# A change to a kernel

A Trainium2 kernel in Tile for eight cores. Each change is traced through the code before it is run; then its result is given, and at the end why.

## The reference

~~~python
import numpy as np
import jax
import jax.numpy as jnp
def _softmax(x, axis=-1):
    return jax.nn.softmax(x, axis=axis)
def _gelu(x):
    return jax.nn.gelu(x, approximate=True)
def _silu(x):
    return jax.nn.silu(x)
def _sigmoid(x):
    return jax.nn.sigmoid(x)
def _layernorm(x, axis=-1, eps=1e-05):
    m = jnp.mean(x, axis=axis, keepdims=True)
    v = jnp.var(x, axis=axis, keepdims=True)
    return (x - m) / jnp.sqrt(v + eps)
def _scatter_add(tgt, idx, src, axis=0):
    return tgt.at[idx].add(src)
def _segment_sum(src, seg, n):
    return jax.ops.segment_sum(src, seg, n)
kernel_name = 'mk_adj_preln_d1_adj_r2_3fd27f'
def setup_float32(seed: int=0):
    np.random.seed(seed)
    _w = jnp.asarray
    def _rec_inputs():
        import jax
        import jax.numpy as jnp
        _gk = jax.random.key(0)
        x = -9.29e-06 + 0.01 * jax.random.normal(jax.random.fold_in(_gk, 1), (8192, 128), jnp.float32)
        _a = jax.random.bernoulli(jax.random.fold_in(_gk, 2), 0.000976562, (8192, 8192))
        _af = _a.astype(jnp.float32)
        adj = _af
        return (x, adj)
    x, adj = _rec_inputs()
    def _L0_gnn_setup():
        import jax, jax.numpy as jnp
        import numpy as np
        N = 2048
        IN_C = 128
        OUT_C = 128
        H = 4
        D = OUT_C // H
        C_CURV = 1.0
        EPS = 1e-15
        MAX_TANH_ARG = 1.0 - 1e-05
        NEG_INF = -1e+30
        def logmap0(x, c):
            sqrt_c = jnp.sqrt(c)
            xn = jnp.maximum(jnp.linalg.norm(x, axis=-1, keepdims=True), EPS)
            arg = jnp.minimum(sqrt_c * xn, MAX_TANH_ARG)
            return jnp.arctanh(arg) * x / (sqrt_c * xn)
        def expmap0(v, c):
            sqrt_c = jnp.sqrt(c)
            vn = jnp.maximum(jnp.linalg.norm(v, axis=-1, keepdims=True), EPS)
            return jnp.tanh(sqrt_c * vn) * v / (sqrt_c * vn)
        key = jax.random.key(0)
        k_x, k_adj, k_w, k_al, k_ar = jax.random.split(key, 5)
        x = 0.01 * jax.random.normal(k_x, (N, IN_C), dtype=jnp.float32)
        adj = (jax.random.uniform(k_adj, (N, N)) < 0.004).astype(jnp.float32)
        lim_w = float(np.sqrt(6.0 / (IN_C + OUT_C)))
        W = jax.random.uniform(k_w, (OUT_C, IN_C), minval=-lim_w, maxval=lim_w, dtype=jnp.float32)
        lim_a = float(np.sqrt(6.0 / (H + D)))
        a_l = jax.random.uniform(k_al, (H, D), minval=-lim_a, maxval=lim_a, dtype=jnp.float32)
        a_r = jax.random.uniform(k_ar, (H, D), minval=-lim_a, maxval=lim_a, dtype=jnp.float32)
        bias = jnp.zeros((OUT_C,), dtype=jnp.float32)
        return {'x': x, 'adj': adj, 'W': W, 'a_l': a_l, 'a_r': a_r, 'bias': bias}
    _L0_gnn_all = _L0_gnn_setup()
    _L0_gnn_in = {k: v for k, v in _L0_gnn_all.items() if k in ('W', 'a_l', 'a_r', 'bias')}
    del _L0_gnn_all
    return {'x': x, 'adj': adj, 'L0_gnn_W': _L0_gnn_in['W'], 'L0_gnn_a_l': _L0_gnn_in['a_l'], 'L0_gnn_a_r': _L0_gnn_in['a_r'], 'L0_gnn_bias': _L0_gnn_in['bias']}
def reference_float32(x, adj, L0_gnn_W, L0_gnn_a_l, L0_gnn_a_r, L0_gnn_bias):
    import jax
    import jax.numpy as jnp
    def _L0_gnn_ref(x, adj, W, a_l, a_r, bias):
        import jax, jax.numpy as jnp
        import numpy as np
        N = 2048
        IN_C = 128
        OUT_C = 128
        H = 4
        D = OUT_C // H
        C_CURV = 1.0
        EPS = 1e-15
        MAX_TANH_ARG = 1.0 - 1e-05
        NEG_INF = -1e+30
        def logmap0(x, c):
            sqrt_c = jnp.sqrt(c)
            xn = jnp.maximum(jnp.linalg.norm(x, axis=-1, keepdims=True), EPS)
            arg = jnp.minimum(sqrt_c * xn, MAX_TANH_ARG)
            return jnp.arctanh(arg) * x / (sqrt_c * xn)
        def expmap0(v, c):
            sqrt_c = jnp.sqrt(c)
            vn = jnp.maximum(jnp.linalg.norm(v, axis=-1, keepdims=True), EPS)
            return jnp.tanh(sqrt_c * vn) * v / (sqrt_c * vn)
        n = x.shape[0]
        x_tan = logmap0(x, C_CURV)
        h = (x_tan @ W.T).reshape(n, H, D)
        e_l = jnp.einsum('nhd,hd->nh', h, a_l)
        e_r = jnp.einsum('nhd,hd->nh', h, a_r)
        logits = e_l[:, None, :] + e_r[None, :, :]
        logits = jax.nn.leaky_relu(logits, negative_slope=0.2)
        adj_hat = adj + jnp.eye(n, dtype=adj.dtype)
        mask = (adj_hat > 0)[:, :, None]
        logits = jnp.where(mask, logits, NEG_INF)
        attn = jax.nn.softmax(logits, axis=1)
        out = jnp.einsum('ijh,jhd->ihd', attn, h).reshape(n, -1)
        out = out + bias
        out = jax.nn.silu(out)
        return expmap0(out, C_CURV)
    h = jnp.maximum(_layernorm(x, axis=-1), 0.0)
    x = x + _L0_gnn_ref(h, adj, L0_gnn_W, L0_gnn_a_l, L0_gnn_a_r, L0_gnn_bias)
    return x
_drawn_inputs = setup_float32
def setup_float32(seed=0):
    import zlib
    import numpy as np
    out = dict(_drawn_inputs(seed))
    spreads = {'L0_gnn_bias': (0.0, 0.1)}
    factors = {}
    for name, (base, spread) in spreads.items():
        noise = np.random.default_rng([zlib.crc32(name.encode()), seed]).standard_normal(out[name].shape)
        drawn = base * np.exp(spread * noise) if base else spread * noise
        out[name] = jnp.asarray(drawn.astype(out[name].dtype))
    for name, factor in factors.items():
        out[name] = (out[name] * factor).astype(out[name].dtype)
    return out
def setup_inputs():
    return {k: jnp.asarray(v).astype(jnp.bfloat16) for k, v in setup_float32(0).items()}
def reference(**inputs):
    out = reference_float32(**{k: v.astype(jnp.float32) for k, v in inputs.items()})
    return jax.tree.map(lambda v: v.astype(jnp.bfloat16), out)
~~~

## The kernel

This version passes the check below.

~~~python
import ml_dtypes
import numpy as np
import concourse.bass as bass
import concourse.tile as tile
from concourse import mybir
BF = mybir.dt.bfloat16
F32 = mybir.dt.float32
I32 = mybir.dt.int32
U16 = mybir.dt.uint16
ALU = mybir.AluOpType
ACTF = mybir.ActivationFunctionType
AX = mybir.AxisListType
N = 8192
NT = 8
S = 8
NE = 124
BOUNDS = [0, 52, 103, 154, 205, 256]
NC_ = 56
F = 16
PW = 22
RAW0 = 135 * 256
SIGN_EXP = -8388608
NPIECE = 4
def input_shard_spec():
    ax = ("core_a", "core_b", "hbm")
    return {"x": (ax, None), "adj": (ax, None)}
def _consts():
    p = np.arange(128)
    o = {}
    o["ident"] = np.eye(128)
    P = np.zeros((128, 128))
    for h in range(4):
        for d in range(32):
            P[h * 32 + d, d * 4 + h] = 1.0
    o["perm"] = P
    o["noti"] = 1.0 - np.eye(128)
    o["us"] = (p[:, None] < p[None, :]) * 1.0
    sel = (p[:, None] % 16 == p[None, :] % 16) * 1.0
    o["sel0"] = sel * (p[None, :] < 64)
    o["sel1"] = sel * (p[None, :] >= 64)
    o["dm"] = np.eye(128) - np.eye(128, k=1)
    o["iota"] = np.tile(p, (128, 1))
    o["blk"] = (p[:, None] // 16 == np.arange(8)[None, :]) * 1.0
    o["iota9"] = np.tile(np.arange(9), (128, 1))
    o["iotap"] = p[:, None]
    o["headm"] = (p[:, None] // 32 == np.arange(4)[None, :]) * 1.0
    o["pw"] = np.tile(2.0 ** (np.arange(16) + 8), (128, 1))
    o["bmask"] = np.tile((p[:, None] // 64 == np.arange(8)[None, :] // 4) * 1.0, (1, 2))
    off, c = {}, 0
    for k, v in o.items():
        off[k] = (c, c + v.shape[1])
        c += v.shape[1]
    return np.concatenate(list(o.values()), axis=1).astype(ml_dtypes.bfloat16), off
def kernel(tc, ins, outs):
    nc = tc.nc
    x, adj = ins["x"], ins["adj"]
    W, a_l, a_r, bias = ins["L0_gnn_W"], ins["L0_gnn_a_l"], ins["L0_gnn_a_r"], ins["L0_gnn_bias"]
    out = outs[0]
    cpack, coff = _consts()
    ncol = cpack.shape[1]
    jj_np = np.arange(512)[None, :] % 256
    group = [list(range(8))]
    with (
        tc.sbuf_pool(name="adjp", bufs=4) as apool,
        tc.sbuf_pool(name="const", bufs=1) as cpool,
        tc.sbuf_pool(name="work", bufs=2) as pool,
        tc.sbuf_pool(name="small", bufs=3) as sp,
        tc.psum_pool(name="pv", bufs=2) as pv,
        tc.psum_pool(name="pt", bufs=2) as pt,
        tc.psum_pool(name="pm", bufs=2) as pm,
        tc.psum_pool(name="pa", bufs=1) as pa,
    ):
        pid = nc.vector.partition_id()
        xp = cpool.tile([128, NT, 128], BF, name="xp")
        xv = x.rearrange("(t p) c -> p t c", p=128)
        nc.sync.dma_start(out=xp[:, 0:4, :], in_=xv[:, 0:4, :])
        nc.sync.dma_start(out=xp[:, 4:8, :], in_=xv[:, 4:8, :])
        lnw = cpool.tile([1, 1], F32, name="lnw")
        nc.vector.memset(lnw[:], 1.0)
        nc.scalar.activation(lnw[:], lnw[:], ACTF.Ln)
        cst = cpool.tile([128, ncol], BF, name="cst")
        nc.scalar.dma_start(out=cst[:], in_=nc.inline_tensor(cpack, name="cpack")[:, :])
        Wsb = cpool.tile([128, 128], BF, name="Wsb")
        nc.scalar.dma_start(out=Wsb[:], in_=W[:, :])
        alr = cpool.tile([128, 2], BF, name="alr")
        nc.scalar.dma_start(out=alr[:, 0:1], in_=a_r.rearrange("h (d o) -> (h d) o", o=1))
        nc.scalar.dma_start(out=alr[:, 1:2], in_=a_l.rearrange("h (d o) -> (h d) o", o=1))
        row = cpool.tile([1, 640], BF, name="row")
        nc.scalar.dma_start(out=row[:, 0:512], in_=nc.inline_tensor(jj_np.astype(ml_dtypes.bfloat16), name="jjrow")[:, :])
        nc.scalar.dma_start(out=row[:, 512:640], in_=bias.rearrange("(o c) -> o c", o=1))
        At = []
        dmas = []
        for t in range(NT):
            A = apool.tile([128, 2, NPIECE, 4096 // NPIECE], BF, name="A")
            src = adj.rearrange("(p t) n -> t p n", t=NT)[t].rearrange("p (e q f) -> p e q f", e=2, q=NPIECE)
            for q in range(NPIECE):
                d = nc.sync.dma_start(out=A[:, :, q, :], in_=src[:, :, q, :])
                if 3 <= len(dmas) < 20:
                    tc.add_manual_dep(d.ins, dmas[-3].ins.name, mybir.DependencyInfo(
                        mybir.DependencyClass.Sync, mybir.DependencyReason.DATA))
                dmas.append(d)
            At.append(A)
            if t == 3:
                xo = cpool.tile([128, NT, 128], BF, name="xo")
                nc.sync.dma_start(out=xo[:], in_=x.rearrange("(p t) c -> p t c", t=NT))
        def C(name):
            lo, hi = coff[name]
            return cst[:, lo:hi]
        ident, perm = C("ident"), C("perm")
        flo, fhi = coff["sel0"][0], coff["iotap"][1]
        cf = cpool.tile([128, fhi - flo], F32, name="cf")
        def CF(name):
            lo, hi = coff[name]
            return cf[:, lo - flo:hi - flo]
        ones = cpool.tile([1, 128], BF, name="ones")
        nc.vector.memset(ones[:], 1.0)
        b255 = cpool.tile([128, 2], F32, name="b255")
        nc.gpsimd.memset(b255[:, 0:1], -255.5)
        nc.gpsimd.memset(b255[:, 1:2], -float(RAW0))
        b21 = cpool.tile([128, 1], F32, name="b21")
        nc.gpsimd.memset(b21[:], 21.0)
        epsb = cpool.tile([128, 1], F32, name="epsb")
        nc.gpsimd.memset(epsb[:], 1e-5)
        nhalf = cpool.tile([128, 4], F32, name="nhalf")
        nc.gpsimd.memset(nhalf[:], -0.5)
        half = cpool.tile([128, NT], F32, name="half")
        nc.gpsimd.memset(half[:], 0.5)
        wk = cpool.tile([128, 16, 128], BF, name="wk")
        for k in range(16):
            nc.scalar.mul(wk[:, k, :], ident, float(2.0 ** (k + 8)))
        nc.scalar.copy(cf[:], cst[:, flo:fhi])
        alrf = cpool.tile([128, 2], F32, name="alrf")
        nc.vector.tensor_copy(alrf[:], alr[:])
        pax = cpool.tile([128, 136], BF, name="pax")
        nc.vector.tensor_copy(pax[:, 0:128], perm)
        nc.vector.tensor_scalar(pax[:, 128:132], C("headm"), alrf[:, 0:1], None, op0=ALU.mult)
        nc.vector.tensor_scalar(pax[:, 132:136], C("headm"), alrf[:, 1:2], None, op0=ALU.mult)
        wtp = pa.tile([128, 136], F32, name="wtp", tag="acc")
        nc.tensor.matmul(wtp[:], Wsb[:], pax[:], start=True, stop=True)
        WTX = cpool.tile([128, 136], BF, name="WTX")
        nc.scalar.copy(WTX[:], wtp[:])
        stats = cpool.tile([128, NT, 6], F32, name="stats")
        mv = cpool.tile([128, NT, 2], F32, name="mv")
        r0 = cpool.tile([128, NT, 128], BF, name="r0")
        sqj = cpool.tile([128, 2, 128], F32, name="sqj")
        qs = cpool.tile([128, NT], F32, name="qs")
        rs = cpool.tile([128, NT], F32, name="rs")
        xt = cpool.tile([128, NT, 128], BF, name="xt")
        xtT = cpool.tile([128, NT * 128], BF, name="xtT")
        mine = cpool.tile([64, NT * 128, 2], BF, name="mine")
        tab = cpool.tile([128, 8, NT * 128 * 2], BF, name="tab")
        with tc.high_priority():
            for g in range(2):
                ts = range(g * 4, g * 4 + 4)
                gs = slice(g * 4, g * 4 + 4)
                for t in ts:
                    nc.vector.bn_stats(stats[:, t, :], xp[:, t, :])
                    nc.vector.bn_aggr(mv[:, t, :], stats[:, t, :])
                    nc.vector.tensor_scalar(r0[:, t, :], xp[:, t, :], mv[:, t, 0:1], 0.0, op0=ALU.subtract, op1=ALU.max)
                    nc.scalar.activation(sqj[:, t % 2, :], r0[:, t, :], ACTF.Square, accum_out=qs[:, t:t + 1])
                q, ve = qs[:, gs], rs[:, gs]
                nc.vector.tensor_scalar(ve, mv[:, gs, 1], 1e-5, None, op0=ALU.add)
                nc.gpsimd.tensor_tensor(ve, ve, nhalf[:], op=ALU.pow)
                wv = sp.tile([128, 4], F32, name="wv")
                nc.vector.tensor_tensor(wv[:], ve, ve, op=ALU.mult)
                nc.vector.scalar_tensor_tensor(wv[:], q, 1e-25, wv[:], op0=ALU.max, op1=ALU.mult)
                th_ = sp.tile([128, 4], F32, name="th_")
                nc.gpsimd.tensor_tensor(th_[:], wv[:], nhalf[:], op=ALU.pow)
                arg = sp.tile([128, 4], F32, name="arg")
                nc.vector.tensor_tensor(arg[:], wv[:], th_[:], op=ALU.mult)
                nc.vector.tensor_scalar(arg[:], arg[:], 1.0 - 1e-5, None, op0=ALU.min)
                den = sp.tile([128, 4], F32, name="den")
                nc.vector.tensor_scalar(den[:], arg[:], -1.0, 1.0, op0=ALU.mult, op1=ALU.add)
                nc.vector.reciprocal(den[:], den[:])
                yv = sp.tile([128, 4], F32, name="yv")
                nc.vector.scalar_tensor_tensor(yv[:], arg[:], 2.0, den[:], op0=ALU.mult, op1=ALU.mult)
                uv = sp.tile([128, 4], F32, name="uv")
                nc.vector.tensor_scalar(uv[:], yv[:], 1.0, None, op0=ALU.add)
                lnu = sp.tile([128, 4], F32, name="lnu")
                nc.scalar.activation(lnu[:], uv[:], ACTF.Ln)
                um = sp.tile([128, 4], F32, name="um")
                nc.vector.tensor_scalar(um[:], uv[:], -1.0, 1e-30, op0=ALU.add, op1=ALU.max)
                nc.vector.reciprocal(um[:], um[:])
                nc.vector.scalar_tensor_tensor(yv[:], yv[:], 0.5, um[:], op0=ALU.mult, op1=ALU.mult)
                nc.vector.tensor_tensor(th_[:], th_[:], ve, op=ALU.mult)
                nc.vector.tensor_tensor(yv[:], yv[:], th_[:], op=ALU.mult)
                sc = sp.tile([128, 4], F32, name="sc")
                nc.vector.tensor_tensor(sc[:], lnu[:], yv[:], op=ALU.mult)
                for t in ts:
                    nc.vector.tensor_scalar(xt[:, t, :], r0[:, t, :], sc[:, t - g * 4:t - g * 4 + 1], None, op0=ALU.mult)
                tpx = pt.tile([128, 512], BF, name="tpx", tag="tp")
                for t in ts:
                    nc.tensor.transpose(tpx[:, (t - g * 4) * 128:(t - g * 4 + 1) * 128], xt[:, t, :], ident)
                cs = slice(g * 512, g * 512 + 512)
                nc.scalar.copy(xtT[:, cs], tpx[:])
                hp = pa.tile([128, 512], F32, name="hp", tag="acc")
                nc.tensor.matmul(hp[:], WTX[:, 0:128], xtT[:, cs], start=True, stop=True)
                nc.scalar.copy(mine[:, cs, 0], hp[0:64, :])
                nc.vector.tensor_copy(mine[:, cs, 1], hp[64:128, :])
        with tc.collective(replica_groups=group, shared_outs=[tab[:]], sems=2) as cc:
            for g in range(2):
                cc.remote_dma_broadcast_einops(tab[0:64, :, g * 1024:(g + 1) * 1024],
                                               mine[:, g * 512:(g + 1) * 512, :].rearrange("p n u -> p (n u)"),
                                               remote_sem=cc.sems[g], repeat="R p f -> S p R f")
            for g in range(2):
                cc.wait_inc(cc.sems[g], 16, acquire=[tab[:]])
        for g in range(2):
            for r in range(2):
                eng = (nc.vector.tensor_copy, nc.scalar.copy)[r]
                eng(tab[64:128, r * 2:r * 2 + 2, g * 1024:(g + 1) * 1024].bitcast(F32),
                    tab[0:64, 4 + r * 2:6 + r * 2, g * 1024:(g + 1) * 1024].bitcast(F32))
        dat = tab[:, 0:4, :].rearrange("p r f -> p (r f)").bitcast(F32)
        hrow = cpool.tile([128, NT, 136], F32, name="hrow")
        xtTp = xtT[:].rearrange("c (p t) -> c p t", t=NT)
        for t0 in range(0, NT, 3):
            n = min(3, NT - t0)
            hq = pa.tile([128, 3, 136], F32, name="hq", tag="acc")
            for t in range(t0, t0 + n):
                nc.tensor.matmul(hq[:, t - t0, :], xtTp[:, :, t], WTX[:], start=True, stop=True)
            nc.scalar.copy(hrow[:, t0:t0 + n, :], hq[:, 0:n, :])
        er, el = hrow[:, :, 128:132], hrow[:, :, 132:136]
        sqv = cpool.tile([128, 4], F32, name="sqv")
        nc.vector.tensor_tensor(sqv[:], WTX[:, 128:132], WTX[:, 128:132], op=ALU.mult)
        onesf = cpool.tile([128, 128], F32, name="onesf")
        nc.vector.memset(onesf[:], 1.0)
        gmp = pm.tile([128, 4], F32, name="gmp", tag="misc")
        nc.tensor.matmul(gmp[:], onesf[:], sqv[:], start=True, stop=True)
        bmx = cpool.tile([128, 4], F32, name="bmx")
        nc.vector.tensor_scalar(bmx[:], gmp[:], 1e-20, None, op0=ALU.max)
        nc.gpsimd.tensor_tensor(bmx[:], bmx[:], half[:, 0:4], op=ALU.pow)
        nc.vector.tensor_scalar(bmx[:], bmx[:], 6.11 * 1.02, None, op0=ALU.mult)
        bmax = bmx[:]
        Mm = cpool.tile([128, NT, 4], F32, name="Mm")
        nc.vector.tensor_tensor(Mm[:], el, bmax.unsqueeze(1).broadcast_to([128, NT, 4]), op=ALU.add)
        nc.vector.scalar_tensor_tensor(Mm[:], Mm[:], 0.2, Mm[:], op0=ALU.mult, op1=ALU.max)
        ls = cpool.tile([128, NT, 4], F32, name="ls")
        nc.vector.tensor_tensor(ls[:], el, er, op=ALU.add)
        nc.vector.scalar_tensor_tensor(ls[:], ls[:], 0.2, ls[:], op0=ALU.mult, op1=ALU.max)
        nc.vector.tensor_tensor(ls[:], ls[:], Mm[:], op=ALU.subtract)
        spr = cpool.tile([128, NT, 132], BF, name="spr")
        nc.scalar.activation(spr[:, :, 128:132], ls[:], ACTF.Exp)
        nc.vector.tensor_tensor(spr[:, :, 0:128].rearrange("p t (d h) -> p t d h", h=4),
                                hrow[:, :, 0:128].rearrange("p t (d h) -> p t d h", h=4),
                                spr[:, :, 128:132].unsqueeze(2).broadcast_to([128, NT, 32, 4]), op=ALU.mult)
        pdup = cpool.tile([128, 2, 2, 64], BF, name="pdup")
        nc.gpsimd.tensor_copy(pdup[:], perm.rearrange("p (u c) -> p u c", u=2).unsqueeze(2).broadcast_to([128, 2, 2, 64]))
        bcp = pm.tile([128, 2, 2, 4], F32, name="bcp", tag="misc")
        for u in range(2):
            for e in range(2):
                nc.tensor.matmul(bcp[:, u, e, :], pdup[:, u, :, :].rearrange("p a c -> p (a c)"), pax[:, 128:132], start=True, stop=True)
        bcol = cpool.tile([128, 2, 8], BF, name="bcol")
        nc.vector.tensor_tensor(bcol[:].rearrange("p u c -> p (u c)"), bcp[:].rearrange("p u e h -> p (u e h)"), C("bmask"), op=ALU.mult)
        bbp = pm.tile([128, 128], F32, name="bbp", tag="misc")
        nc.tensor.matmul(bbp[:], ones[:], row[:, 512:640], start=True, stop=True)
        biasb = cpool.tile([128, 128], F32, name="biasb")
        nc.scalar.copy(biasb[:], bbp[:])
        Pay = cpool.tile([128, NT, 2, PW], F32, name="Pay")
        for e in range(2):
            nc.gpsimd.tensor_copy(Pay[:, :, e, 17:18], CF("iotap").unsqueeze(1).broadcast_to([128, NT, 1]))
            nc.gpsimd.tensor_copy(Pay[:, :, e, 18:22], el)
        G = [cpool.tile([128, S * 128], F32, name="G%d" % i) for i in range(2)]
        for i in range(2):
            nc.gpsimd.memset(G[i][:, 1020:1024], 0.0)
        Call = cpool.tile([128, NT, 2, NC_], F32, name="Call")
        Sacc = cpool.tile([128, NT, 4], F32, name="Sacc")
        dall = cpool.tile([128, NT, 2], BF, name="dall")
        zall = cpool.tile([128, NT, 128], F32, name="zall")
        zn = cpool.tile([128, NT], F32, name="zn")
        tn = cpool.tile([128, NT], F32, name="tn")
        og = cpool.tile([128, NT, 128], BF, name="og")
        sgj = cpool.tile([128, 512], BF, name="sgj")
        for t in range(NT):
            A = At[t]
            Af = A[:].rearrange("p e q f -> p (e q f)")
            dsl = Af[:, bass.ds(pid * 1024, 1024)].rearrange("p (m t) -> p m t", t=NT)[:, :, t]
            nc.vector.tensor_tensor(dsl, dsl, C("noti"), op=ALU.mult)
            v = pv.tile([128, 2, 256], F32, name="v")
            vf = v[:].rearrange("p e w -> p (e w)")
            nc.tensor.matmul(vf, ones[:], row[:, 0:512], start=True, stop=False)
            Ak = A[:].rearrange("p e q (k w) -> p e (q k) w", w=256)
            for k in range(16):
                nc.tensor.matmul(v[:], wk[:, k, :], Ak[:, :, k, :], start=False, stop=(k == 15))
            Ct = Call[:, t, :, :]
            for e in range(2):
                for c in range(5):
                    nc.vector.max(Ct[:, e, c * 8:c * 8 + 8], v[:, e, BOUNDS[c]:BOUNDS[c + 1]])
            nc.scalar.activation(sgj[:], vf, ACTF.Sign, bias=b255[:, 0:1], accum_out=Sacc[:, t, 0:1])
            T = sp.tile([128, 2, 40], F32, name="T")
            nc.vector.tensor_single_scalar(T[:].bitcast(I32), Ct[:, :, 0:40].bitcast(I32), SIGN_EXP, op=ALU.bitwise_and)
            nc.vector.tensor_tensor(T[:], Ct[:, :, 0:40], T[:], op=ALU.subtract)
            for e in range(2):
                nc.vector.max(Ct[:, e, 40:48], T[:, e, :])
            T2 = sp.tile([128, 2, 8], F32, name="T2")
            nc.vector.tensor_single_scalar(T2[:].bitcast(I32), Ct[:, :, 40:48].bitcast(I32), SIGN_EXP, op=ALU.bitwise_and)
            nc.vector.tensor_tensor(Ct[:, :, 48:56], Ct[:, :, 40:48], T2[:], op=ALU.subtract)
            for e in range(2):
                nc.scalar.activation(sgj[:, 0:NC_], Ct[:, e, :], ACTF.Sign, bias=b255[:, 0:1], accum_out=Sacc[:, t, 1 + e:2 + e])
            nc.scalar.activation(dall[:, t, :], Sacc[:, t, 1:3], ACTF.Relu, bias=b21[:, 0:1], scale=0.5)
            nc.scalar.activation(sgj[:, 0:80].rearrange("p (e c) -> p e c", e=2), Ct[:, :, 0:40], ACTF.Sign, bias=b255[:, 0:1], accum_out=Sacc[:, t, 3:4])
            Fv = sp.tile([128, 2, F], F32, name="Fv")
            Cs = sp.tile([128, 2, NC_], F32, name="Cs")
            for e in range(2):
                nc.vector.max(Fv[:, e, 0:8], Ct[:, e, :])
                nc.vector.match_replace(Cs[:, e, :], Fv[:, e, 0:8], Ct[:, e, :], 0.0)
                nc.vector.max(Fv[:, e, 8:16], Cs[:, e, :])
            E = sp.tile([128, 2, F], I32, name="E")
            nc.vector.tensor_single_scalar(E[:], Fv[:].bitcast(I32), 23, op=ALU.logical_shift_right)
            JI = sp.tile([128, 2, F], I32, name="JI")
            nc.vector.tensor_copy(JI[:], Fv[:])
            nc.vector.tensor_single_scalar(JI[:], JI[:], 255, op=ALU.bitwise_and)
            raw = Pay[:, t, :, 0:16]
            nc.vector.scalar_tensor_tensor(raw, E[:], 256.0, JI[:], op0=ALU.mult, op1=ALU.add)
            offp = pm.tile([128, 2], F32, name="offp", tag="misc")
            nc.tensor.matmul(offp[:], C("us"), dall[:, t, :], start=True, stop=True)
            nc.scalar.copy(Pay[:, t, :, 16], offp[:])
            B = pool.tile([128, 2, 128], F32, name="B")
            for e in range(2):
                nc.vector.tensor_scalar(B[:, e, :], CF("iota"), Pay[:, t, e, 16:17], None, op0=ALU.is_ge)
            dpp = pm.tile([128, 2, 15], F32, name="dpp", tag="misc")
            nc.tensor.matmul(dpp[:], CF("dm"), Pay[:, t, :, 7:22], start=True, stop=True)
            dps = sp.tile([128, 2, 15], F32, name="dps")
            nc.scalar.copy(dps[:], dpp[:])
            yp = pm.tile([128, 2, 15], F32, name="yp", tag="misc")
            for e in range(2):
                nc.tensor.matmul(yp[:, e, :], B[:, e, :], dps[:, e, :], start=True, stop=True)
            Y = sp.tile([128, 2, 15], F32, name="Y")
            nc.scalar.copy(Y[:], yp[:])
            se = sp.tile([128, 2], F32, name="se")
            nc.vector.tensor_scalar(se[:], Y[:, :, 9], -1.0, CF("iotap"), op0=ALU.mult, op1=ALU.add)
            j9 = sp.tile([128, 9], F32, name="j9")
            for e in range(2):
                nc.vector.scalar_tensor_tensor(j9[:], CF("iota9"), se[:, e:e + 1], Y[:, e, 0:9], op0=ALU.is_equal, op1=ALU.mult,
                                               accum_out=Pay[:, t, e, 7:8])
            raw8 = Pay[:, t, :, 0:8]
            X = sp.tile([128, 2, S, 8], F32, name="X")
            nc.vector.tensor_tensor(X[:], raw8.unsqueeze(3).broadcast_to([128, 2, S, 8]),
                                    CF("blk").unsqueeze(1).unsqueeze(1).broadcast_to([128, 2, S, 8]), op=ALU.mult)
            ip = pm.tile([128, 8 * S], F32, name="ip", tag="misc")
            nc.tensor.matmul(ip[:], CF("sel0"), X[:, 0].rearrange("p s q -> p (s q)"), start=True, stop=False)
            nc.tensor.matmul(ip[:], CF("sel1"), X[:, 1].rearrange("p s q -> p (s q)"), start=False, stop=True)
            idx = sp.tile([128, 8 * S], U16, name="idx")
            nc.scalar.activation(idx[:], ip[:], ACTF.Relu, bias=b255[:, 1:2])
            OT = pool.tile([128, 2, 128], BF, name="OT")
            for e in range(2):
                nc.vector.tensor_scalar(OT[:, e, :], C("iota"), Y[:, e, 10:11], None, op0=ALU.is_equal)
            pen = sp.tile([128, 2, S], F32, name="pen")
            nc.vector.tensor_scalar(pen[:], raw8, float(RAW0), -1e30, op0=ALU.is_lt, op1=ALU.mult)
            AE = sp.tile([128, 2, S, 4], F32, name="AE")
            nc.vector.tensor_tensor(AE[:], pen[:].unsqueeze(3).broadcast_to([128, 2, S, 4]),
                                    el[:, t, :].unsqueeze(1).unsqueeze(1).broadcast_to([128, 2, S, 4]), op=ALU.add)
            nc.vector.tensor_tensor(AE[:, :, 7, :], pen[:, :, 7].unsqueeze(2).broadcast_to([128, 2, 4]), Y[:, :, 11:15], op=ALU.add)
            Me = sp.tile([128, 2, 4], F32, name="Me")
            nc.vector.tensor_tensor(Me[:], Y[:, :, 11:15], bmax.unsqueeze(1).broadcast_to([128, 2, 4]), op=ALU.add)
            nc.vector.scalar_tensor_tensor(Me[:], Me[:], 0.2, Me[:], op0=ALU.mult, op1=ALU.max)
            g = G[t % 2]
            nc.gpsimd.indirect_copy(g[:, 0:1020], dat, idx[:], i_know_this_is_slow=True)
            gv = g[:].bitcast(BF).rearrange("p (s i u) -> p s i u", s=S, u=2)
            bl = pa.tile([128, S, 2, 4], F32, name="bl", tag="bl")
            for s in range(S):
                for u in range(2):
                    nc.tensor.matmul(bl[:, s, :, :].rearrange("p e h -> p (e h)"), gv[:, s, :, u], bcol[:, u, :], start=(u == 0), stop=(u == 1))
            gr = pool.tile([128, 2, S, 128], BF, name="gr")
            for b in range(2):
                tp = pt.tile([128, 4, 2, 2, 64], BF, name="tp", tag="tp")
                for s in range(4):
                    for u in range(2):
                        nc.tensor.transpose(tp[:, s, u, :, :].rearrange("p e c -> p (e c)"), gv[:, b * 4 + s, :, u], ident)
                for e in range(2):
                    nc.scalar.copy(gr[:, e, b * 4:b * 4 + 4, :].rearrange("p s (u c) -> p (s u) c", u=2),
                                   tp[:, :, :, e, :].rearrange("p s u c -> p (s u) c"))
            L = sp.tile([128, 2, S, 4], F32, name="L")
            nc.vector.tensor_tensor(L[:], bl[:].rearrange("p s e h -> p e s h"), AE[:], op=ALU.add)
            nc.vector.scalar_tensor_tensor(L[:], L[:], 0.2, L[:], op0=ALU.mult, op1=ALU.max)
            nc.vector.tensor_tensor(L[:, :, 0:7, :], L[:, :, 0:7, :], Mm[:, t, :].unsqueeze(1).unsqueeze(1).broadcast_to([128, 2, 7, 4]), op=ALU.subtract)
            nc.vector.tensor_tensor(L[:, :, 7, :], L[:, :, 7, :], Me[:], op=ALU.subtract)
            pr = pool.tile([128, 2 * S, 132], BF, name="pr")
            nc.scalar.activation(pr[:, :, 128:132], L[:].rearrange("p e s h -> p (e s) h"), ACTF.Exp)
            nc.vector.tensor_tensor(pr[:, :, 0:128].rearrange("p s (d h) -> p s d h", h=4),
                                    gr[:].rearrange("p e s (d h) -> p (e s) d h", h=4),
                                    pr[:, :, 128:132].unsqueeze(2).broadcast_to([128, 2 * S, 32, 4]), op=ALU.mult)
            acc = pa.tile([128, 132], F32, name="acc", tag="acc")
            nc.tensor.matmul(acc[:], ident, spr[:, t, :], start=True, stop=False)
            for j in range(2 * S):
                lhs = OT[:, j // S, :] if j % S == S - 1 else ident
                nc.tensor.matmul(acc[:], lhs, pr[:, j, :], start=False, stop=(j == 2 * S - 1))
            rec = sp.tile([128, 4], F32, name="rec")
            nc.vector.reciprocal(rec[:], acc[:, 128:132])
            y = sp.tile([128, 4, 32], F32, name="y")
            nc.vector.tensor_tensor(y[:], acc[:, 0:128].rearrange("p (d h) -> p h d", h=4), rec[:].unsqueeze(2).broadcast_to([128, 4, 32]), op=ALU.mult)
            yf = y[:].rearrange("p h d -> p (h d)")
            nc.vector.tensor_tensor(yf, yf, biasb[:], op=ALU.add)
            th = sp.tile([128, 128], F32, name="th")
            nc.scalar.activation(th[:], yf, ACTF.Tanh, scale=0.5)
            nc.vector.scalar_tensor_tensor(zall[:, t, :], th[:], 1.0, yf, op0=ALU.add, op1=ALU.mult)
            nc.scalar.activation(th[:], zall[:, t, :], ACTF.Square, scale=0.5, accum_out=zn[:, t:t + 1])
            if t in (3, 6, 7):
                lo = {3: 0, 6: 4, 7: 7}[t]
                n = t + 1 - lo
                zs, ns = zn[:, lo:t + 1], tn[:, lo:t + 1]
                nc.vector.tensor_scalar(zs, zs, 1e-30, None, op0=ALU.max)
                nc.gpsimd.tensor_tensor(zs, zs, half[:, 0:n], op=ALU.pow)
                nc.scalar.activation(ns, zs, ACTF.Tanh)
                nc.vector.reciprocal(zs, zs)
                nc.vector.scalar_tensor_tensor(ns, ns, 0.5, zs, op0=ALU.mult, op1=ALU.mult)
                for tt in range(lo, t + 1):
                    nc.vector.scalar_tensor_tensor(og[:, tt, :], zall[:, tt, :], tn[:, tt:tt + 1], xo[:, tt, :], op0=ALU.mult, op1=ALU.add)
        full = cpool.tile([128, 8, NT, 128], BF, name="full")
        with tc.collective(replica_groups=group, shared_outs=[full[:]], sems=1) as cc:
            (recv,) = cc.sems
            cc.remote_dma_broadcast_einops(full[:].rearrange("p r t c -> p r (t c)"), og[:].rearrange("p t c -> p (t c)"),
                                           remote_sem=recv, repeat="R p f -> S p R f")
            cc.wait_inc(recv, 16, acquire=[full[:]])
        nc.sync.dma_start(out=out.rearrange("(r p t) c -> p r t c", p=128, t=NT), in_=full[:])
~~~

## The check

Each version is built for the chip and then run in the instruction-level simulator with its race detector on. The run must end, and the outputs must be finite and agree with the reference within bounds. A version can fail by a data race, a semaphore race, a deadlock, NaN or inf, wrong values, a read of memory that it has not written, or a refusal by the build. The simulator fills memory that was never written with NaN and refuses most reads of bytes that still belong to an earlier tile. Tile gives a tile its slot at its first write; tiles of one tag take their slots in the order in which the code first writes them, while other ready work may be reordered; a deadlock over slots is found when the kernel is built.

## Change 1, to the kernel above

~~~diff
--- before.py
+++ after.py
@@ -65,6 +65,7 @@
         tc.sbuf_pool(name="const", bufs=1) as cpool,
         tc.sbuf_pool(name="work", bufs=2) as pool,
         tc.sbuf_pool(name="small", bufs=3) as sp,
+        tc.sbuf_pool(name="ahead", bufs=4) as xp4,
         tc.psum_pool(name="pv", bufs=2) as pv,
         tc.psum_pool(name="pt", bufs=2) as pt,
         tc.psum_pool(name="pm", bufs=2) as pm,
@@ -269,7 +270,7 @@
         tn = cpool.tile([128, NT], F32, name="tn")
         og = cpool.tile([128, NT, 128], BF, name="og")
         sgj = cpool.tile([128, 512], BF, name="sgj")
-        for t in range(NT):
+        def extract(t):
             A = At[t]
             Af = A[:].rearrange("p e q f -> p (e q f)")
             dsl = Af[:, bass.ds(pid * 1024, 1024)].rearrange("p (m t) -> p m t", t=NT)[:, :, t]
@@ -338,22 +339,25 @@
             ip = pm.tile([128, 8 * S], F32, name="ip", tag="misc")
             nc.tensor.matmul(ip[:], CF("sel0"), X[:, 0].rearrange("p s q -> p (s q)"), start=True, stop=False)
             nc.tensor.matmul(ip[:], CF("sel1"), X[:, 1].rearrange("p s q -> p (s q)"), start=False, stop=True)
-            idx = sp.tile([128, 8 * S], U16, name="idx")
+            idx = xp4.tile([128, 8 * S], U16, name="idx")
             nc.scalar.activation(idx[:], ip[:], ACTF.Relu, bias=b255[:, 1:2])
-            OT = pool.tile([128, 2, 128], BF, name="OT")
+            OT = xp4.tile([128, 2, 128], BF, name="OT")
             for e in range(2):
                 nc.vector.tensor_scalar(OT[:, e, :], C("iota"), Y[:, e, 10:11], None, op0=ALU.is_equal)
             pen = sp.tile([128, 2, S], F32, name="pen")
             nc.vector.tensor_scalar(pen[:], raw8, float(RAW0), -1e30, op0=ALU.is_lt, op1=ALU.mult)
-            AE = sp.tile([128, 2, S, 4], F32, name="AE")
+            AE = xp4.tile([128, 2, S, 4], F32, name="AE")
             nc.vector.tensor_tensor(AE[:], pen[:].unsqueeze(3).broadcast_to([128, 2, S, 4]),
                                     el[:, t, :].unsqueeze(1).unsqueeze(1).broadcast_to([128, 2, S, 4]), op=ALU.add)
             nc.vector.tensor_tensor(AE[:, :, 7, :], pen[:, :, 7].unsqueeze(2).broadcast_to([128, 2, 4]), Y[:, :, 11:15], op=ALU.add)
-            Me = sp.tile([128, 2, 4], F32, name="Me")
+            Me = xp4.tile([128, 2, 4], F32, name="Me")
             nc.vector.tensor_tensor(Me[:], Y[:, :, 11:15], bmax.unsqueeze(1).broadcast_to([128, 2, 4]), op=ALU.add)
             nc.vector.scalar_tensor_tensor(Me[:], Me[:], 0.2, Me[:], op0=ALU.mult, op1=ALU.max)
             g = G[t % 2]
             nc.gpsimd.indirect_copy(g[:, 0:1020], dat, idx[:], i_know_this_is_slow=True)
+            return g, OT, AE, Me
+        def post(t, st):
+            g, OT, AE, Me = st
             gv = g[:].bitcast(BF).rearrange("p (s i u) -> p s i u", s=S, u=2)
             bl = pa.tile([128, S, 2, 4], F32, name="bl", tag="bl")
             for s in range(S):
@@ -404,6 +408,13 @@
                 nc.vector.scalar_tensor_tensor(ns, ns, 0.5, zs, op0=ALU.mult, op1=ALU.mult)
                 for tt in range(lo, t + 1):
                     nc.vector.scalar_tensor_tensor(og[:, tt, :], zall[:, tt, :], tn[:, tt:tt + 1], xo[:, tt, :], op0=ALU.mult, op1=ALU.add)
+        LA = 2
+        state = {}
+        for t in range(NT + LA):
+            if t < NT:
+                state[t] = extract(t)
+            if t >= LA:
+                post(t - LA, state.pop(t - LA))
         full = cpool.tile([128, 8, NT, 128], BF, name="full")
         with tc.collective(replica_groups=group, shared_outs=[full[:]], sems=1) as cc:
             (recv,) = cc.sems
~~~

### Trace

1. The hunks, in order.
- Hunk 1 adds SBUF pool "ahead" with `bufs=4`.
- Hunk 2 turns the loop body into `extract(t)`.
- Hunk 3 moves `idx`, `OT`, `AE`, `Me` into that pool. It ends `extract` after the `indirect_copy` into `g = G[t % 2]`, and `post(t, st)` unpacks `g, OT, AE, Me`. PSUM tags `bl`, `tp`, `acc` stay in `post`; `v` and `misc` stay in `extract`.
- Hunk 4 adds the driver: `LA = 2`, ten trips, `extract(t)` first and then `post(t - LA, ...)`.

2. Space for hunk 1. Per partition, `idx` is 128 B, `OT` 512 B, `AE` 256 B, `Me` 32 B. Four slots of each replace three (`idx`, `AE`, `Me`) or two (`OT`), so growth is 128 + 1024 + 256 + 32 = 1440 B.
The large residents are `A` at 4 x 16384 = 65536, `tab` 32768, `full` 16384, the two `G` tiles 8192, and about 46 KB of other constants. "work" holds about 19 KB and "small" about 12 KB. The sum is near 200 KB against the roughly 208 KiB (212992 B) that the Trainium skill's SBUF page gives as usable. More than 5 KiB of margin remains, so the growth fits.

3. Names crossing the split. `post` reads `g, OT, AE, Me` from its tuple. `Mm`, `spr`, `bcol`, `ident`, `biasb`, `zall`, `zn`, `tn`, `og`, `xo`, `half` are enclosing variables written before or persisting by index. `Y`, `pen`, `raw8`, `X`, `A`, `v` are used only in `extract`. No name is left unbound, and no operand changes engine or memory space.

4. Slots of "ahead": can four run out?
- Trip 0 writes slot 0 of each tag and trip 1 slot 1. Trip 2 writes slot 2, after which `post(0)` reads slot 0 of `OT`, `AE`, `Me`.
- Trip 3 takes slot 3 and then `post(1)` runs. Trip 4 needs slot 0, whose last reader is `post(0)` in trip 2, already traced.
- Three generations are live at most, against four slots. `idx` is released by the `indirect_copy` inside `extract`.
- Trips 8 and 9 allocate nothing there. No wait on a future reader arises.

5. Slots elsewhere: does the reorder close a cycle? `A` has four slots and every reader of `At[t]` is in `extract(t)`, so the adjacency loads do not depend on `post`. The `misc` tiles (`offp`, `dpp`, `yp`, `ip`) are written and evacuated within `extract`, two slots in rotation. `tp`, `bl`, `acc` are written and read within `post`. The first writes of the `misc`, `tp`, `bl` and `acc` tags therefore follow their predecessors' readers, and no deadlock over slots appears.

6. Shared one-off tiles. `sgj` is scratch whose contents are not consumed. `Pay`, `Call`, `Sacc`, `dall` are indexed by `t` in `extract` and not used in `post`. `zall`, `zn`, `tn`, `og` are indexed in `post`, where the `t in (3, 6, 7)` branch still receives 0 to 7 in order. All eight `og` columns are written before the final collective.

7. The gather buffers: does `g` still hold tile t's rows when `post(t)` reads it? The deciding lines are `g = G[t % 2]`, `nc.gpsimd.indirect_copy(g[:, 0:1020], dat, idx[:], ...)` and `gv = g[:].bitcast(BF)...`. The two `G` tiles come from `cpool` once and are not rotated by a tag, so the tuple carries a reference to the same memory.
- Trip 0: `extract(0)` writes `G[0]`; no post.
- Trip 1: `extract(1)` writes `G[1]`; no post.
- Trip 2: `extract(2)` has 2 % 2 = 0 and writes `G[0]` again. Only then does `post(0)` read `G[0]`, finding the rows of tile 2.
- Trip 3: `extract(3)` overwrites `G[1]`, then `post(1)` reads tile 3's rows.
- Trip 5: `extract(5)` overwrites `G[1]`, then `post(3)` reads tile 5's rows.
- Trip 7: `extract(7)` overwrites `G[1]`, then `post(5)` reads tile 7's rows.
- Trip 8: no extract; `post(6)` reads `G[0]`, last written by `extract(6)`. Correct.
- Trip 9: `post(7)` reads `G[1]` from `extract(7)`. Correct.
Tiles 0 to 5 thus consume the gather of tile t + 2.

8. Is step 7 a race rather than wrong data? The dependencies come from access history in code order. The second `indirect_copy` is recorded before the `bl` matmuls and the transposes of `post(0)`, so those reads are ordered after that write. The write of trip 4 into `G[0]` is ordered after the reads of `post(0)`. Every access is ordered, only against the wrong generation, so the race detector has no unordered pair here.

9. Does the stale pairing give a memory fault or NaN? `G[i][:, 1020:1024]` is zeroed beforehand and columns 0 to 1019 are written by each copy, so all bytes are defined. Unused slots in `idx` come out of Relu as 0 and gather a real row.
In `post(0)`, `AE` keeps tile 0's `pen`, so a slot empty in tile 0 reaches about -2e29 after the leaky step and Exp gives 0. A slot occupied in tile 0 takes whatever row tile 2 fetched there. `bmax` is a bound built from the weight vector's norm and not from a particular neighbour, so `L - Mm` does not overflow for another row. `acc[:, 128:132]` still includes the positive self term from `spr`, so the reciprocal stays finite. The result is finite.

10. Size of the error. A node has about 8 neighbours besides itself, and nearly all of its gathered terms now belong to a node two sub-rows away in the `(p t)` layout, or are row 0 where that node has fewer entries. With a tangent norm near 6.1 and weights up to 0.153, entries of `h` differ between nodes by tenths, and averaging about nine leaves differences around a tenth or more. The residual `x` is only about 0.01, so it does not hide them. Six of eight tiles on every core are affected, and the final broadcast spreads them to the whole output. The check's exact bounds are not printed, but this is a different neighbourhood, not a rounding change.

11. Weighing. Space, slots, names and ordering close. The certain fault on every schedule is the distance of 2 with a modulus of 2 on `G`, where `extract(t)` is issued ahead of `post(t - 2)`. The forecast is finite output with wrong aggregation for tiles 0 to 5.

Verdict before the run: it gives wrong values (chance of passing: 3 in 100).

### Result

The version gave wrong values.

~~~text
AssertionError: relative error 5.831587e-01 > 2e-2
assert 0.5831586932446362 < 0.02
~~~

## Trying a fix

Step 7 found this fault. The relative error 5.831587e-01 against the bound 2e-2 is its wrong aggregation for tiles 0 to 5. With `LA = 2`, three gathers are live at once, so `G` needs three tiles, zeroed tails and modulus 3; that keeps the look-ahead.

~~~diff
--- before.py
+++ after.py
@@ -260,6 +260,6 @@
             nc.gpsimd.tensor_copy(Pay[:, :, e, 17:18], CF("iotap").unsqueeze(1).broadcast_to([128, NT, 1]))
             nc.gpsimd.tensor_copy(Pay[:, :, e, 18:22], el)
-        G = [cpool.tile([128, S * 128], F32, name="G%d" % i) for i in range(2)]
-        for i in range(2):
+        G = [cpool.tile([128, S * 128], F32, name="G%d" % i) for i in range(3)]
+        for i in range(3):
             nc.gpsimd.memset(G[i][:, 1020:1024], 0.0)
         Call = cpool.tile([128, NT, 2, NC_], F32, name="Call")
@@ -354,5 +354,5 @@
             nc.vector.tensor_tensor(Me[:], Y[:, :, 11:15], bmax.unsqueeze(1).broadcast_to([128, 2, 4]), op=ALU.add)
             nc.vector.scalar_tensor_tensor(Me[:], Me[:], 0.2, Me[:], op0=ALU.mult, op1=ALU.max)
-            g = G[t % 2]
+            g = G[t % 3]
             nc.gpsimd.indirect_copy(g[:, 0:1020], dat, idx[:], i_know_this_is_slow=True)
             return g, OT, AE, Me
~~~

`extract(t)` now overwrites tile t - 3, whose `post` was traced one trip earlier, so `post(t - 2)` reads its own rows. The third `G` adds 4096 B: about 204000 B becomes about 208100 B of about 212,800 B, which fits narrowly. PSUM and the tagged slots are unchanged, and other state carried across the split is indexed by `t` or has four slots. The remaining risk is mainly that space total. Chance of passing: 93 in 100.

The patched version passed the check.

The run confirms that the patched version builds, fits and agrees with the reference; it was not run on a chip. The patch cures the fault: each `indirect_copy` now fills a tile whose rows are already consumed in code order. It keeps `LA = 2` and gives up only 4096 B per partition. The pass shows that the space suffices, not the forecast's exact totals. The three changed lines were tested together. No further place to mend shows.

## Why change 1 failed

The rule is that Tile orders accesses to one memory by code order, so a handle to a fixed `cpool` tile promises nothing about its contents at a later read. A buffer chosen by modulus needs one tile for each generation alive at once, here `LA + 1`. Before the change two sufficed, because each tile's reads followed its copy within one trip.

A chip would be harmed too (not run): the wrong order is in the emitted program itself.

The trace in hindsight. The forecast was right, and step 7 decided it. Recounted: growth 128 + 1024 + 256 + 32 = 1440 B, at most three live generations against four slots, 8192 × 0.000976562 ≈ 8 neighbours, and -1e30 × 0.2 = -2e29 all hold. Step 2's total near 200 KB was a rounded sum; the version did build, and the patched version fitted with 4096 B more. Step 10 could not use the bound, which was not printed; the message settles that the error exceeds it. It also agrees with steps 5, 8 and 9: no deadlock, race or NaN was reported.

To carry over. When a loop is split so that a producer runs several trips ahead, check each buffer chosen by hand with a modulus: the next write to the same buffer must come, in code order, after the last read of the earlier tile. Enlarging the pools of the other handed-over tiles does not protect it.
